# A change to a kernel

A Trainium2 kernel in raw Bass. Each change is traced through the code before it is run; then its result is given, and at the end why.

## The inputs

From the reference program:

~~~python
kernel_name = 'mk_conv_seq_d2_conv_nchw512_r4_376f6e'
~~~

The reference program's inputs, by name, type and shape:

~~~text
x: float32 [16, 128, 16, 16]
L0_conv_text_emb: float32 [192]
L0_conv_density_w: float32 [128]
L0_conv_density_b: float32 []
L0_conv_sparse_w: float32 [64, 128]
L0_conv_sparse_b: float32 [64]
L0_conv_text_w: float32 [64, 192]
L0_conv_text_b: float32 [64]
L0_conv_out_w: float32 [128, 64]
L0_conv_out_b: float32 [128]
L1_conv_Wq: float32 [16, 128]
L1_conv_bq: float32 [16]
L1_conv_Wk: float32 [16, 128]
L1_conv_bk: float32 [16]
L1_conv_Wv: float32 [128, 128]
L1_conv_bv: float32 [128]
L1_conv_gamma: float32 [1]
~~~

## The kernel

This version passes the check below.

~~~python
from contextlib import ExitStack
import concourse.bass as bass
from concourse import mybir
from concourse.alu_op_type import AluOpType as ALU
ACT = mybir.ActivationFunctionType
AX = mybir.AxisListType
F32 = mybir.dt.float32
BF16 = mybir.dt.bfloat16
U32 = mybir.dt.uint32
TOPK = 25
SIGMOID_IS_ONE = 16.635532
SIGMOID_IS_ZERO = -88.72284
TAKEN = -3.0e38
KEY_COPIES = [3, 3, 2]
def parameter_columns(C, E, T, D):
    widths = [("density_w", 1), ("density_b", 1), ("gamma", 1), ("bv", 1), ("out_b", 1), ("bqk", 1),
              ("wvT", C), ("wqkT", 2 * D), ("outwT", C), ("sparse_w", C), ("sparse_b", 1), ("text_b", 1),
              ("text_wT", 2 * E), ("emb", 2)]
    at, columns = 0, {}
    for name, width in widths:
        columns[name] = slice(at, at + width)
        at += width
    return columns, at
def sparse_fusion_attention(nc, x, params, E, T, D, out):
    B, C, H, W = x.shape
    HW = H * W
    QUAD = 32
    GB = 128 // QUAD
    G = B // GB
    PB = 2
    NP = B // PB
    JC = HW // 128
    NS = sum(KEY_COPIES)
    K = NS * D
    STACK_DMAS = 2 + len(KEY_COPIES)
    STACK_LOADS = [[0, 1], [2, 3]]
    HB = B // 2
    VC = C + 1
    assert C == 128 and 2 * D == QUAD and B == G * GB
    COLS, PAR_COLS = parameter_columns(C, E, T, D)
    PAR_EARLY = COLS["outwT"].start
    parts_dram = nc.dram_tensor("parts_dram", (3, D, 2, B, HW), BF16, kind="Internal").ap()
    part_write = parts_dram.rearrange("t d s b n -> t b (d s) n")
    part_read = parts_dram.rearrange("t d s b n -> s (t d) (b n)")
    x_view = x.rearrange("b c h w -> c b (h w)")
    out_view = out.rearrange("b c h w -> c b (h w)")
    with ExitStack() as ctx:
        def sb(name, shape, dt=F32):
            return ctx.enter_context(nc.sbuf_tensor(name, shape, dt))
        def sem(name):
            return ctx.enter_context(nc.semaphore(name))
        bank = [ctx.enter_context(nc.psum_tensor(f"bank{i}", [128, 512], F32)) for i in range(8)]
        def block_of(name, rows):
            return par[0:rows, COLS[name]]
        tok = sb("tok", [128, B, HW])
        fused = sb("fused", [128, B, HW])
        par = sb("par", [128, PAR_COLS])
        density_w_col, density_b_col = block_of("density_w", C), block_of("density_b", 128)
        gamma_col, bv_col, out_b_col = block_of("gamma", C), block_of("bv", C), block_of("out_b", C)
        bqk_col = block_of("bqk", 128)
        wvT_raw, wqkT, outwT = block_of("wvT", C), block_of("wqkT", C), block_of("outwT", E)
        sparse_rows = block_of("sparse_w", E)
        sparse_b_col, text_b_col = block_of("sparse_b", E), block_of("text_b", E)
        text_wT, emb_cols = block_of("text_wT", T // 2), block_of("emb", T // 2)
        wvT = sb("wvT", [C, C])
        gbv = sb("gbv", [C, 1])
        fuseT = sb("fuseT", [C, C])
        e_sum = sb("e_sum", [E, 1])
        c_col = sb("c_col", [C, 1])
        table_loader = sb("table_loader", [C, 1])
        dens_w = sb("dens_w", [C, 2, QUAD])
        ident = sb("ident", [128, 128])
        key_a = sb("key_a", [128, 2, HW])
        key_b = sb("key_b", [128, 2, HW])
        top8 = sb("top8", [128, 8])
        last8 = sb("last8", [128, 8])
        mask = sb("mask", [128, 2, HW], BF16)
        sel = sb("sel", [128, HB, 128], BF16)
        rem1 = sb("rem1", [128, 2, HW])
        parts = sb("parts", [128, G, 3, HW], BF16)
        q_stack = sb("q_stack", [K, B, HW], BF16)
        k_stack = sb("k_stack", [K, B, HW], BF16)
        val = sb("val", [128, B, JC, VC])
        ones = sb("ones", [128, 128], BF16)
        neg_max = sb("neg_max", [128, 2, JC])
        shift = sb("shift", [128, 2, JC, 128], BF16)
        ew = sb("ew", [128, 2, JC, HW])
        rsum = sb("rsum", [128, 2, JC])
        att = sb("att", [128, 2, JC, C])
        x_in = [sem(f"x_in{i}") for i in range(NP)]
        par_in = [sem("par_in0"), sem("par_in1")]
        dens_w_zero = sem("dens_w_zero")
        dens_w_ready = sem("dens_w_ready")
        ident_zero = sem("ident_zero")
        ident_ready = sem("ident_ready")
        sel_zero = sem("sel_zero")
        const_ready = sem("const_ready")
        wvT_ready = sem("wvT_ready")
        fuse_done = sem("fuse_done")
        fuse_ready = sem("fuse_ready")
        text_done = sem("text_done")
        text_ready = sem("text_ready")
        c_done = sem("c_done")
        c_ready = sem("c_ready")
        logits_done = sem("logits_done")
        keys_ready = sem("keys_ready")
        topk_step = sem("topk_step")
        mask_ready = sem("mask_ready")
        fused_done = sem("fused_done")
        fused_ready = sem("fused_ready")
        bcast_done = sem("bcast_done")
        tok_ready = sem("tok_ready")
        qk_done = sem("qk_done")
        qk_ready = sem("qk_ready")
        p0_ready = sem("p0_ready")
        r1_ready = sem("r1_ready")
        p1_ready = sem("p1_ready")
        p2_ready = sem("p2_ready")
        parts_out = [sem(f"parts_out{n}") for n in range(len(STACK_LOADS))]
        stack_in = [sem(f"stack_in{n}") for n in range(len(STACK_LOADS))]
        val_done = sem("val_done")
        val_ready = sem("val_ready")
        s_done = sem("s_done")
        max_ready = sem("max_ready")
        shift_ready = sem("shift_ready")
        st_done = sem("st_done")
        ew_ready = sem("ew_ready")
        att_done = sem("att_done")
        rsum_ready = sem("rsum_ready")
        att_ready = sem("att_ready")
        back_done = sem("back_done")
        res_ready = sem("res_ready")
        stored = sem("stored")
        block = ctx.enter_context(nc.Block())
        @block.sync
        def _(sp):
            sp.dma_start(par[:, 0:PAR_EARLY], params[:, 0:PAR_EARLY]).then_inc(par_in[0], 16)
            for i in range(NP):
                sp.dma_start(tok[:, PB * i:PB * (i + 1), :],
                             x_view[:, PB * i:PB * (i + 1), :]).then_inc(x_in[i], 16)
                if i == 0:
                    sp.dma_start(par[:, PAR_EARLY:], params[:, PAR_EARLY:]).then_inc(par_in[1], 16)
            for n, groups in enumerate(STACK_LOADS):
                for g in groups:
                    for t, ready in enumerate((p0_ready, p1_ready, p2_ready)):
                        sp.wait_ge(ready, g + 1)
                        sp.dma_start(part_write[t, GB * g:GB * (g + 1)], parts[:, g, t, :]
                                     ).then_inc(parts_out[n], 16)
                sp.wait_ge(parts_out[n], 16 * 3 * len(groups))
                lo, hi = GB * groups[0], GB * (groups[-1] + 1)
                queries, keys = part_read[0, :, HW * lo:HW * hi], part_read[1, :, HW * lo:HW * hi]
                chunk = HW * (hi - lo)
                loads = [(q_stack, slice(0, 6 * D), queries.unsqueeze(0).to_broadcast([2, 3 * D, chunk])),
                         (q_stack, slice(6 * D, K), queries[0:2 * D])]
                for part, copies in enumerate(KEY_COPIES):
                    first = D * sum(KEY_COPIES[:part])
                    loads.append((k_stack, slice(first, first + D * copies),
                                  keys[D * part:D * (part + 1)].unsqueeze(0).to_broadcast(
                                      [copies, D, chunk])))
                for stack, rows, source in loads:
                    sp.dma_start(stack[rows, lo:hi, :], source).then_inc(stack_in[n], 16)
            with sp.Fori(0, B) as b:
                sp.wait_ge(res_ready, b + 1)
                sp.dma_start(out_view[:, b, :], tok[:, b, :]).then_inc(stored, 16)
            sp.wait_ge(stored, 16 * B)
        @block.gpsimd
        def _(pool):
            pool.memset(sel[:], 0.0).then_inc(sel_zero, 1)
            pool.wait_ge(sel_zero, 1)
            sel_view = sel[:].rearrange("p (g j) n -> p g j n", j=GB)
            pool.affine_select(out=sel_view, in_=sel_view, compare_op=ALU.not_equal, fill=1.0, base=0,
                               pattern=[[-1, 2], [-QUAD, GB], [0, 128]], channel_multiplier=1)
            pool.memset(ones[:], 1.0)
            pool.memset(val[:, :, :, C:VC], 1.0).then_inc(const_ready, 1)
            pool.memset(ident[:], 0.0).then_inc(ident_zero, 1)
            pool.wait_ge(ident_zero, 1)
            pool.affine_select(out=ident[:], in_=ident[:], compare_op=ALU.not_equal, fill=1.0, base=0,
                               pattern=[[-1, 128]], channel_multiplier=1).then_inc(ident_ready, 1)
            for g in range(G):
                pool.wait_ge(p1_ready, g + 1)
                pool.tensor_tensor(parts[:, g, 2, :], rem1[:, g % 2, :], parts[:, g, 1, :], ALU.subtract
                                   ).then_inc(p2_ready, 1)
            def shift_step(b, s, reused):
                pool.wait_ge(max_ready, b + 1)
                if reused:
                    pool.wait_ge(st_done, b - 1)
                pool.tensor_tensor(shift[:, s], ident[:].unsqueeze(1).to_broadcast([128, JC, 128]),
                                   neg_max[:, s, :].unsqueeze(2).to_broadcast([128, JC, 128]),
                                   ALU.mult).then_inc(shift_ready, 1)
            pool.wait_ge(ident_ready, 1)
            shift_step(0, 0, False)
            shift_step(1, 1, False)
            with pool.Fori(1, B // 2) as i:
                shift_step(2 * i, 0, True)
                shift_step(2 * i + 1, 1, True)
        @block.scalar
        def _(act):
            act.wait_ge(par_in[0], 16)
            act.activation(table_loader[:], gamma_col, ACT.Exp)
            act.wait_ge(c_done, 1)
            act.activation(c_col[:], bank[7][:, 0:1], ACT.Identity, bias=out_b_col).then_inc(c_ready, 1)
            act.wait_ge(c_ready, 1)
            def fused_out(i):
                act.wait_ge(fused_done, i + 1)
                act.activation(fused[:, PB * i:PB * (i + 1), :],
                               bank[1 + i % 2][:].rearrange("p (b n) -> p b n", b=PB),
                               ACT.Identity, bias=c_col[:]).then_inc(fused_ready, 1)
            def first_part(g):
                act.wait_ge(qk_done, g + 1)
                act.activation(parts[:, g, 0, :], bank[5 + g % 2][:, 0:HW], ACT.Identity, bias=bqk_col
                               ).then_inc(p0_ready, 1)
            def second_part(g):
                act.wait_ge(r1_ready, g + 1)
                act.copy(parts[:, g, 1, :], rem1[:, g % 2, :]).then_inc(p1_ready, 1)
            def val_out(i):
                act.wait_ge(val_done, i + 1)
                act.copy(val[:, PB * i:PB * (i + 1), :, 0:C],
                         bank[7 * (1 - i % 2)][:].rearrange("p (b j n) -> p b j n", b=PB, j=JC)
                         ).then_inc(val_ready, 1)
            for i in range(4):
                fused_out(i)
            first_part(0)
            fused_out(4)
            second_part(0)
            first_part(1)
            fused_out(5)
            second_part(1)
            fused_out(6)
            fused_out(7)
            act.wait_ge(const_ready, 1)
            for i in range(NP // 2):
                val_out(i)
            first_part(2)
            second_part(2)
            val_out(4)
            first_part(3)
            second_part(3)
            val_out(5)
            def exp_step(b, s, reused):
                act.wait_ge(st_done, b + 1)
                if reused:
                    act.wait_ge(att_done, b - 1)
                act.activation(ew[:, s], bank[3 + s][:].rearrange("p (j n) -> p j n", j=JC), ACT.Exp
                               ).then_inc(ew_ready, 1)
            val_out(6)
            exp_step(0, 0, False)
            exp_step(1, 1, False)
            val_out(7)
            with act.Fori(1, B // 2) as i:
                exp_step(2 * i, 0, True)
                exp_step(2 * i + 1, 1, True)
        @block.vector
        def _(dve):
            steps = [0]
            def chain(ins):
                steps[0] += 1
                ins.then_inc(topk_step, 1)
                dve.wait_ge(topk_step, steps[0])
            dve.memset(dens_w[:], 0.0).then_inc(dens_w_zero, 1)
            dve.memset(last8[:], TAKEN)
            dve.wait_ge(dens_w_zero, 1)
            dve.wait_ge(par_in[0], 16)
            for g in range(2):
                last = dve.tensor_copy(dens_w[:, g, g:g + 1], density_w_col)
            last.then_inc(dens_w_ready, 1)
            dve.tensor_scalar(wvT[:], wvT_raw, gamma_col, None, ALU.mult)
            dve.tensor_tensor(gbv[:], bv_col, gamma_col, ALU.mult).then_inc(wvT_ready, 1)
            dve.wait_ge(par_in[1], 16)
            dve.wait_ge(text_done, 1)
            dve.tensor_scalar(e_sum[:], bank[7][0:E, 0:1], sparse_b_col, text_b_col, ALU.add, ALU.add
                              ).then_inc(text_ready, 1)
            dve.wait_ge(fuse_done, 1)
            dve.tensor_copy(fuseT[:], bank[6][:, 0:C]).then_inc(fuse_ready, 1)
            def token_step(i):
                pair = slice(PB * i, PB * (i + 1))
                dve.wait_ge(fused_ready, i + 1)
                dve.wait_ge(bcast_done, i + 1)
                dve.copy_predicated(tok[:, pair, :],
                                    bank[3 + i % 2][:].rearrange("p (b n) -> p b n", b=PB).bitcast(U32),
                                    fused[:, pair, :]).then_inc(tok_ready, 1)
            def remainder(g):
                dve.wait_ge(p0_ready, g + 1)
                if g >= 2:
                    dve.wait_ge(p2_ready, g - 1)
                dve.scalar_tensor_tensor(out=rem1[:, g % 2, :], in0=bank[5 + g % 2][:, 0:HW],
                                         scalar=bqk_col, in1=parts[:, g, 0, :],
                                         op0=ALU.add, op1=ALU.subtract).then_inc(r1_ready, 1)
            def keys_out(h):
                dve.wait_ge(logits_done, h + 1)
                chain(dve.tensor_scalar(key_b[:, h], bank[5 * h][:, 0:HW], density_b_col, SIGMOID_IS_ONE,
                                        ALU.add, ALU.min))
                dve.tensor_scalar(key_a[:, h], key_b[:, h], SIGMOID_IS_ZERO, None, ALU.max
                                  ).then_inc(keys_ready, 1)
                dve.wait_ge(keys_ready, h + 1)
            def top_k_round(h, r):
                keys, free = (key_a, key_b) if r % 2 == 0 else (key_b, key_a)
                chain(dve.max(top8[:], keys[:, h]))
                chain(dve.match_replace(out=free[:, h], in_to_replace=top8[:], in_values=keys[:, h],
                                        imm_value=TAKEN))
            def top_k_last(h):
                chain(dve.max(top8[:], key_b[:, h]))
                chain(dve.tensor_copy(last8[:, 0:TOPK % 8], top8[:, 0:TOPK % 8]))
                chain(dve.match_replace(out=key_a[:, h], in_to_replace=last8[:], in_values=key_b[:, h],
                                        imm_value=TAKEN))
                dve.tensor_scalar(mask[:, h], key_a[:, h], TAKEN, None, ALU.is_equal
                                  ).then_inc(mask_ready, 1)
            assert TOPK // 8 == 3
            keys_out(0)
            for r in range(3):
                top_k_round(0, r)
            top_k_last(0)
            keys_out(1)
            for i in range(NP // 2):
                token_step(i)
            remainder(0)
            top_k_round(1, 0)
            remainder(1)
            top_k_round(1, 1)
            top_k_round(1, 2)
            top_k_last(1)
            for i in range(NP // 2, NP):
                token_step(i)
            remainder(2)
            remainder(3)
            def max_step(b, s):
                dve.wait_ge(s_done, b + 1)
                dve.tensor_reduce(neg_max[:, s, :], bank[1 + s][:].rearrange("p (c n) -> p c n", c=JC),
                                  axis=AX.X, op=ALU.max, negate=True).then_inc(max_ready, 1)
            def norm_step(b, s):
                o = bank[5 + s][:].rearrange("p (c n) -> p c n", c=JC)
                dve.wait_ge(att_done, b + 1)
                dve.reciprocal(rsum[:, s, :], o[:, :, C]).then_inc(rsum_ready, 1)
                dve.wait_ge(rsum_ready, b + 1)
                dve.tensor_tensor(att[:, s], o[:, :, 0:C],
                                  rsum[:, s, :].unsqueeze(2).to_broadcast([128, JC, C]),
                                  ALU.mult).then_inc(att_ready, 1)
            def result_step(b, s):
                dve.wait_ge(back_done, b + 1)
                dve.scalar_tensor_tensor(out=tok[:, b, :], in0=bank[7 * (1 - s)][:, 0:HW],
                                         scalar=gbv[:], in1=tok[:, b, :],
                                         op0=ALU.add, op1=ALU.add).then_inc(res_ready, 1)
            dve.wait_ge(wvT_ready, 1)
            for b in range(4):
                max_step(b, b % 2)
            norm_step(0, 0)
            max_step(4, 0)
            norm_step(1, 1)
            result_step(0, 0)
            with dve.Fori(1, B // 2 - 2) as i:
                for s in range(2):
                    max_step(2 * i + s + 3, 1 - s)
                    norm_step(2 * i + s, s)
                    result_step(2 * i + s - 1, 1 - s)
            for b in range(B - 4, B):
                if b + 3 < B:
                    max_step(b + 3, (b + 3) % 2)
                norm_step(b, b % 2)
                result_step(b - 1, (b - 1) % 2)
            result_step(B - 1, (B - 1) % 2)
        @block.tensor
        def _(pe):
            def density(g):
                for j in range(GB):
                    if j % PB == 0:
                        pe.wait_ge(x_in[(GB * g + j) // PB], 16)
                    last = pe.matmul(bank[5 * (g // 2)][QUAD * j:QUAD * (j + 1), 0:HW],
                                     dens_w[:, g % 2, :], tok[:, GB * g + j, :],
                                     start=g % 2 == 0, stop=g % 2 == 1)
                if g % 2 == 1:
                    last.then_inc(logits_done, 1)
            def fuse(i):
                if i >= 2:
                    pe.wait_ge(fused_ready, i - 1)
                pe.matmul(bank[1 + i % 2][:], fuseT[:],
                          tok[:, PB * i:PB * (i + 1), :].rearrange("p b n -> p (b n)"),
                          start=True, stop=True).then_inc(fused_done, 1)
            pe.wait_ge(dens_w_ready, 1)
            density(0)
            pe.wait_ge(par_in[1], 16)
            for t in range(2):
                last = pe.matmul(bank[7][0:E, 0:1], text_wT[:, E * t:E * (t + 1)], emb_cols[:, t:t + 1],
                                 start=t == 0, stop=t == 1)
            last.then_inc(text_done, 1)
            pe.matmul(bank[6][:, 0:C], sparse_rows, outwT, start=True, stop=True).then_inc(fuse_done, 1)
            density(1)
            pe.wait_ge(text_ready, 1)
            pe.matmul(bank[7][:, 0:1], outwT, e_sum[:], start=True, stop=True).then_inc(c_done, 1)
            pe.wait_ge(fuse_ready, 1)
            fuse(0)
            density(2)
            density(3)
            fuse(1)
            fuse(2)
            def broadcast(i):
                if i >= 2:
                    pe.wait_ge(tok_ready, i - 1)
                for b in range(PB * i, PB * (i + 1)):
                    last = pe.matmul(bank[3 + i % 2][:, HW * (b % PB):HW * (b % PB + 1)],
                                     sel[:, b % HB, :], mask[:, b // HB], start=True, stop=True)
                last.then_inc(bcast_done, 1)
            def project(g):
                if g == 0:
                    pe.wait_ge(keys_ready, 2)
                if g >= 2:
                    pe.wait_ge(r1_ready, g - 1)
                for j in range(GB):
                    if j % PB == 0:
                        pe.wait_ge(tok_ready, (GB * g + j) // PB + 1)
                    last = pe.matmul(bank[5 + g % 2][QUAD * j:QUAD * (j + 1), 0:HW], wqkT,
                                     tok[:, GB * g + j, :], start=True, stop=True)
                last.then_inc(qk_done, 1)
            def values(i):
                if i == 0:
                    pe.wait_ge(c_ready, 1)
                    pe.wait_ge(wvT_ready, 1)
                if i >= 2:
                    pe.wait_ge(val_ready, i - 1)
                for c in range(PB * JC):
                    last = pe.matmul(bank[7 * (1 - i % 2)][:, 128 * c:128 * (c + 1)],
                                     tok[:, PB * i + c // JC, 128 * (c % JC):128 * (c % JC + 1)],
                                     wvT[:], start=True, stop=True)
                last.then_inc(val_done, 1)
            pe.wait_ge(const_ready, 1)
            pe.wait_ge(mask_ready, 1)
            broadcast(0)
            broadcast(1)
            fuse(3)
            broadcast(2)
            project(0)
            broadcast(3)
            fuse(4)
            project(1)
            fuse(5)
            fuse(6)
            fuse(7)
            values(0)
            values(1)
            pe.wait_ge(mask_ready, 2)
            broadcast(4)
            broadcast(5)
            values(2)
            broadcast(6)
            values(3)
            project(2)
            broadcast(7)
            values(4)
            project(3)
            values(5)
            def scores(b, s):
                for c in range(JC):
                    last = pe.matmul(bank[1 + s][:, HW * c:HW * (c + 1)],
                                     q_stack[:, b, 128 * c:128 * (c + 1)], k_stack[:, b, :],
                                     start=True, stop=True)
                last.then_inc(s_done, 1)
            def scores_transposed(b, s, reused):
                pe.wait_ge(shift_ready, b + 1)
                if reused:
                    pe.wait_ge(ew_ready, b - 1)
                sh = shift[:, s].rearrange("p c n -> p (c n)")
                pe.matmul(bank[3 + s][:], ones[:], sh.unsqueeze(1).to_broadcast([128, JC, HW]),
                          start=True, stop=False)
                for c in range(JC):
                    last = pe.matmul(bank[3 + s][:, HW * c:HW * (c + 1)],
                                     k_stack[:, b, 128 * c:128 * (c + 1)], q_stack[:, b, :],
                                     start=False, stop=c == JC - 1)
                last.then_inc(st_done, 1)
            def attend(b, s, reused):
                pe.wait_ge(ew_ready, b + 1)
                if reused:
                    pe.wait_ge(att_ready, b - 1)
                for c in range(JC):
                    for j in range(JC):
                        last = pe.matmul(bank[5 + s][:, HW * c:HW * c + VC],
                                         ew[:, s, j, 128 * c:128 * (c + 1)], val[:, b, j, :],
                                         start=j == 0, stop=j == JC - 1)
                last.then_inc(att_done, 1)
            def back(b, s, reused):
                pe.wait_ge(att_ready, b + 1)
                if reused:
                    pe.wait_ge(res_ready, b - 1)
                for c in range(JC):
                    last = pe.transpose(bank[7 * (1 - s)][:, 128 * c:128 * (c + 1)], att[:, s, c, :],
                                        ident[:])
                last.then_inc(back_done, 1)
            def step(b, s):
                scores_transposed(b + 1, 1 - s, True)
                scores(b + 3, 1 - s)
                attend(b, s, True)
                back(b - 1, 1 - s, True)
            pe.wait_ge(stack_in[0], 16 * STACK_DMAS)
            pe.wait_ge(fused_ready, NP)
            scores(0, 0)
            scores(1, 1)
            values(6)
            scores_transposed(0, 0, False)
            scores(2, 0)
            scores_transposed(1, 1, False)
            scores(3, 1)
            values(7)
            pe.wait_ge(r1_ready, G)
            pe.wait_ge(val_ready, NP - 2)
            attend(0, 0, False)
            scores_transposed(2, 0, True)
            scores(4, 0)
            attend(1, 1, False)
            pe.wait_ge(val_ready, NP)
            pe.wait_ge(ident_ready, 1)
            back(0, 0, False)
            with pe.Fori(1, HB // 2 - 2) as i:
                step(2 * i, 0)
                step(2 * i + 1, 1)
            step(HB - 4, 0)
            pe.wait_ge(stack_in[1], 16 * STACK_DMAS)
            step(HB - 3, 1)
            with pe.Fori(HB // 2 - 1, B // 2 - 2) as i:
                step(2 * i, 0)
                step(2 * i + 1, 1)
            step(B - 4, 0)
            for b in range(B - 3, B):
                if b + 1 < B:
                    scores_transposed(b + 1, (b + 1) % 2, True)
                attend(b, b % 2, True)
                back(b - 1, (b - 1) % 2, True)
            back(B - 1, 1, True)
_OUTS = [((16, 128, 16, 16), 'float32')]
def kernel(x, L0_conv_text_emb, L0_conv_density_w, L0_conv_density_b, L0_conv_sparse_w, L0_conv_sparse_b,
           L0_conv_text_w, L0_conv_text_b, L0_conv_out_w, L0_conv_out_b, L1_conv_Wq, L1_conv_bq, L1_conv_Wk,
           L1_conv_bk, L1_conv_Wv, L1_conv_bv, L1_conv_gamma):
    import numpy as _np
    import concourse.bacc as _bacc
    from concourse import mybir as _mybir
    from concourse.bass_utils import run_bass_kernel_spmd as _run
    C, E, T, D = x.shape[1], L0_conv_sparse_w.shape[0], L0_conv_text_w.shape[1], L1_conv_Wq.shape[0]
    columns, width = parameter_columns(C, E, T, D)
    params = _np.zeros((128, width), _np.float32)
    a = _np.asarray
    params[:, columns["density_w"]] = a(L0_conv_density_w)[:, None]
    params[:, columns["density_b"]] = a(L0_conv_density_b)
    params[:, columns["gamma"]] = a(L1_conv_gamma)[0]
    params[:, columns["bv"]] = a(L1_conv_bv)[:, None]
    params[:, columns["out_b"]] = a(L0_conv_out_b)[:, None]
    for row in range(0, 128, 2 * D):
        params[row:row + 2 * D:2, columns["bqk"]] = a(L1_conv_bq)[:, None]
        params[row + 1:row + 2 * D:2, columns["bqk"]] = a(L1_conv_bk)[:, None]
    params[:, columns["wvT"]] = a(L1_conv_Wv).T
    first = columns["wqkT"].start
    params[:, first:first + 2 * D:2] = a(L1_conv_Wq).T
    params[:, first + 1:first + 2 * D:2] = a(L1_conv_Wk).T
    params[0:E, columns["outwT"]] = a(L0_conv_out_w).T
    params[0:E, columns["sparse_w"]] = a(L0_conv_sparse_w)
    params[0:E, columns["sparse_b"]] = a(L0_conv_sparse_b)[:, None]
    params[0:E, columns["text_b"]] = a(L0_conv_text_b)[:, None]
    for t in range(2):
        first = columns["text_wT"].start + E * t
        params[0:T // 2, first:first + E] = a(L0_conv_text_w)[:, T // 2 * t:T // 2 * (t + 1)].T
        params[0:T // 2, columns["emb"].start + t] = a(L0_conv_text_emb)[T // 2 * t:T // 2 * (t + 1)]
    nc = _bacc.Bacc("TRN2", target_bir_lowering=False, num_devices=1)
    arrays = {"in_x_dram": _np.ascontiguousarray(x), "in_params_dram": params}
    ins = [nc.dram_tensor(name, v.shape, _mybir.dt.from_np(v.dtype), kind="ExternalInput").ap()
           for name, v in arrays.items()]
    outs = [nc.dram_tensor(f"out_{i}_dram", shape, _mybir.dt.from_np(_np.dtype(dtype)), kind="ExternalOutput").ap()
            for i, (shape, dtype) in enumerate(_OUTS)]
    sparse_fusion_attention(nc, *ins, E, T, D, *outs)
    r = _run(nc, [arrays], core_ids=[0])
    got = tuple(r.results[0][f"out_{i}_dram"] for i in range(len(_OUTS)))
    return got[0]
~~~

## The check

Each version is built for the chip and then run in the instruction-level simulator with its race detector on. The run must end, and the outputs must be finite and agree with the reference within bounds. A version can fail by a data race, a semaphore race, a deadlock, NaN or inf, wrong values, a read of memory that it has not written, or a refusal by the build. The simulator fills memory that was never written with NaN and refuses most reads of bytes that still belong to an earlier tile. The race detector takes semaphore waits and drains, with what follows from them, as order. Queue order serves between TensorE's matmuls and transposes, except in the row-tile case below; on another engine it does not order a compute instruction's write after an earlier compute instruction's read, whatever the distance. It also counts as data races, when nothing orders them, two engines on one PSUM bank and 32-partition quadrant, reads included; two matmuls from different row tiles of one tiling mode into one bank and quadrant; and two Pool instructions in which different Q7 cores both read or both write the same 16 partitions, the cores being counted from each operand's start partition. A wait on an engine's compute instruction covers its earlier compute instructions. Most reads of SBUF or PSUM bytes last written under another tensor's name are refused, padding included.

## Change 1, to the kernel above

~~~diff
--- before.py
+++ after.py
@@ -11,7 +11,7 @@
 SIGMOID_IS_ONE = 16.635532
 SIGMOID_IS_ZERO = -88.72284
 TAKEN = -3.0e38
-KEY_COPIES = [3, 3, 2]
+KEY_COPIES = [3, 2, 1]
 def parameter_columns(C, E, T, D):
     widths = [("density_w", 1), ("density_b", 1), ("gamma", 1), ("bv", 1), ("out_b", 1), ("bqk", 1),
               ("wvT", C), ("wqkT", 2 * D), ("outwT", C), ("sparse_w", C), ("sparse_b", 1), ("text_b", 1),
@@ -31,12 +31,12 @@
     NP = B // PB
     JC = HW // 128
     NS = sum(KEY_COPIES)
-    K = NS * D
-    STACK_DMAS = 2 + len(KEY_COPIES)
+    KP = NS * D
+    STACK_DMAS = 2 * len(KEY_COPIES)
     STACK_LOADS = [[0, 1], [2, 3]]
     HB = B // 2
     VC = C + 1
-    assert C == 128 and 2 * D == QUAD and B == G * GB
+    assert C == 128 and 2 * D == QUAD and B == G * GB and KP + QUAD == 128
     COLS, PAR_COLS = parameter_columns(C, E, T, D)
     PAR_EARLY = COLS["outwT"].start
     parts_dram = nc.dram_tensor("parts_dram", (3, D, 2, B, HW), BF16, kind="Internal").ap()
@@ -78,12 +78,11 @@
         sel = sb("sel", [128, HB, 128], BF16)
         rem1 = sb("rem1", [128, 2, HW])
         parts = sb("parts", [128, G, 3, HW], BF16)
-        q_stack = sb("q_stack", [K, B, HW], BF16)
-        k_stack = sb("k_stack", [K, B, HW], BF16)
+        q_stack = sb("q_stack", [128, B, HW], BF16)
+        k_stack = sb("k_stack", [128, B, HW], BF16)
         val = sb("val", [128, B, JC, VC])
-        ones = sb("ones", [128, 128], BF16)
-        neg_max = sb("neg_max", [128, 2, JC])
-        shift = sb("shift", [128, 2, JC, 128], BF16)
+        neg_max = sb("neg_max", [128, 2, JC, QUAD], BF16)
+        ident16 = sb("ident16", [128, 128], BF16)
         ew = sb("ew", [128, 2, JC, HW])
         rsum = sb("rsum", [128, 2, JC])
         att = sb("att", [128, 2, JC, C])
@@ -95,6 +94,7 @@
         ident_ready = sem("ident_ready")
         sel_zero = sem("sel_zero")
         const_ready = sem("const_ready")
+        shift_const = sem("shift_const")
         wvT_ready = sem("wvT_ready")
         fuse_done = sem("fuse_done")
         fuse_ready = sem("fuse_ready")
@@ -122,6 +122,7 @@
         val_ready = sem("val_ready")
         s_done = sem("s_done")
         max_ready = sem("max_ready")
+        shift_done = sem("shift_done")
         shift_ready = sem("shift_ready")
         st_done = sem("st_done")
         ew_ready = sem("ew_ready")
@@ -149,16 +150,13 @@
                 sp.wait_ge(parts_out[n], 16 * 3 * len(groups))
                 lo, hi = GB * groups[0], GB * (groups[-1] + 1)
                 queries, keys = part_read[0, :, HW * lo:HW * hi], part_read[1, :, HW * lo:HW * hi]
-                chunk = HW * (hi - lo)
-                loads = [(q_stack, slice(0, 6 * D), queries.unsqueeze(0).to_broadcast([2, 3 * D, chunk])),
-                         (q_stack, slice(6 * D, K), queries[0:2 * D])]
                 for part, copies in enumerate(KEY_COPIES):
                     first = D * sum(KEY_COPIES[:part])
-                    loads.append((k_stack, slice(first, first + D * copies),
-                                  keys[D * part:D * (part + 1)].unsqueeze(0).to_broadcast(
-                                      [copies, D, chunk])))
-                for stack, rows, source in loads:
-                    sp.dma_start(stack[rows, lo:hi, :], source).then_inc(stack_in[n], 16)
+                    rows = slice(first, first + D * copies)
+                    sp.dma_start(q_stack[rows, lo:hi, :], queries[0:D * copies]).then_inc(stack_in[n], 16)
+                    sp.dma_start(k_stack[rows, lo:hi, :],
+                                 keys[D * part:D * (part + 1)].unsqueeze(0).to_broadcast(
+                                     [copies, D, HW * (hi - lo)])).then_inc(stack_in[n], 16)
             with sp.Fori(0, B) as b:
                 sp.wait_ge(res_ready, b + 1)
                 sp.dma_start(out_view[:, b, :], tok[:, b, :]).then_inc(stored, 16)
@@ -170,29 +168,22 @@
             sel_view = sel[:].rearrange("p (g j) n -> p g j n", j=GB)
             pool.affine_select(out=sel_view, in_=sel_view, compare_op=ALU.not_equal, fill=1.0, base=0,
                                pattern=[[-1, 2], [-QUAD, GB], [0, 128]], channel_multiplier=1)
-            pool.memset(ones[:], 1.0)
             pool.memset(val[:, :, :, C:VC], 1.0).then_inc(const_ready, 1)
             pool.memset(ident[:], 0.0).then_inc(ident_zero, 1)
             pool.wait_ge(ident_zero, 1)
             pool.affine_select(out=ident[:], in_=ident[:], compare_op=ALU.not_equal, fill=1.0, base=0,
                                pattern=[[-1, 128]], channel_multiplier=1).then_inc(ident_ready, 1)
+            pool.wait_ge(ident_ready, 1)
+            pool.tensor_copy(ident16[:], ident[:]).then_inc(shift_const, 1)
+            pool.wait_ge(shift_const, 1)
+            pool.memset(neg_max[:], 0.0).then_inc(shift_const, 1)
+            pool.wait_ge(shift_const, 2)
+            pool.memset(k_stack[KP:128], 1.0).then_inc(shift_const, 1)
+            pool.wait_ge(shift_const, 3)
             for g in range(G):
                 pool.wait_ge(p1_ready, g + 1)
                 pool.tensor_tensor(parts[:, g, 2, :], rem1[:, g % 2, :], parts[:, g, 1, :], ALU.subtract
                                    ).then_inc(p2_ready, 1)
-            def shift_step(b, s, reused):
-                pool.wait_ge(max_ready, b + 1)
-                if reused:
-                    pool.wait_ge(st_done, b - 1)
-                pool.tensor_tensor(shift[:, s], ident[:].unsqueeze(1).to_broadcast([128, JC, 128]),
-                                   neg_max[:, s, :].unsqueeze(2).to_broadcast([128, JC, 128]),
-                                   ALU.mult).then_inc(shift_ready, 1)
-            pool.wait_ge(ident_ready, 1)
-            shift_step(0, 0, False)
-            shift_step(1, 1, False)
-            with pool.Fori(1, B // 2) as i:
-                shift_step(2 * i, 0, True)
-                shift_step(2 * i + 1, 1, True)
         @block.scalar
         def _(act):
             act.wait_ge(par_in[0], 16)
@@ -242,13 +233,23 @@
                     act.wait_ge(att_done, b - 1)
                 act.activation(ew[:, s], bank[3 + s][:].rearrange("p (j n) -> p j n", j=JC), ACT.Exp
                                ).then_inc(ew_ready, 1)
+            def shift_out(b, s):
+                act.wait_ge(shift_done, b + 1)
+                act.copy(q_stack[KP:128, b, :], bank[1 + s][KP:128, 0:HW]).then_inc(shift_ready, 1)
+            shift_out(0, 0)
             val_out(6)
+            shift_out(1, 1)
             exp_step(0, 0, False)
+            shift_out(2, 0)
             exp_step(1, 1, False)
             val_out(7)
-            with act.Fori(1, B // 2) as i:
-                exp_step(2 * i, 0, True)
-                exp_step(2 * i + 1, 1, True)
+            shift_out(3, 1)
+            with act.Fori(1, B // 2 - 1) as i:
+                for s in range(2):
+                    exp_step(2 * i + s, s, True)
+                    shift_out(2 * i + s + 2, s)
+            exp_step(B - 2, 0, True)
+            exp_step(B - 1, 1, True)
         @block.vector
         def _(dve):
             steps = [0]
@@ -324,7 +325,7 @@
             remainder(3)
             def max_step(b, s):
                 dve.wait_ge(s_done, b + 1)
-                dve.tensor_reduce(neg_max[:, s, :], bank[1 + s][:].rearrange("p (c n) -> p c n", c=JC),
+                dve.tensor_reduce(neg_max[:, s, :, 0], bank[1 + s][:].rearrange("p (c n) -> p c n", c=JC),
                                   axis=AX.X, op=ALU.max, negate=True).then_inc(max_ready, 1)
             def norm_step(b, s):
                 o = bank[5 + s][:].rearrange("p (c n) -> p c n", c=JC)
@@ -340,6 +341,7 @@
                                          scalar=gbv[:], in1=tok[:, b, :],
                                          op0=ALU.add, op1=ALU.add).then_inc(res_ready, 1)
             dve.wait_ge(wvT_ready, 1)
+            dve.wait_ge(shift_const, 3)
             for b in range(4):
                 max_step(b, b % 2)
             norm_step(0, 0)
@@ -449,20 +451,23 @@
             def scores(b, s):
                 for c in range(JC):
                     last = pe.matmul(bank[1 + s][:, HW * c:HW * (c + 1)],
-                                     q_stack[:, b, 128 * c:128 * (c + 1)], k_stack[:, b, :],
+                                     q_stack[0:KP, b, 128 * c:128 * (c + 1)], k_stack[0:KP, b, :],
                                      start=True, stop=True)
                 last.then_inc(s_done, 1)
+            def shift(b, s):
+                pe.wait_ge(max_ready, b + 1)
+                for c in range(JC):
+                    last = pe.matmul(bank[1 + s][KP:128, 128 * c:128 * (c + 1)], neg_max[:, s, c, :],
+                                     ident16[:], start=True, stop=True)
+                last.then_inc(shift_done, 1)
             def scores_transposed(b, s, reused):
                 pe.wait_ge(shift_ready, b + 1)
                 if reused:
                     pe.wait_ge(ew_ready, b - 1)
-                sh = shift[:, s].rearrange("p c n -> p (c n)")
-                pe.matmul(bank[3 + s][:], ones[:], sh.unsqueeze(1).to_broadcast([128, JC, HW]),
-                          start=True, stop=False)
                 for c in range(JC):
                     last = pe.matmul(bank[3 + s][:, HW * c:HW * (c + 1)],
                                      k_stack[:, b, 128 * c:128 * (c + 1)], q_stack[:, b, :],
-                                     start=False, stop=c == JC - 1)
+                                     start=True, stop=True)
                 last.then_inc(st_done, 1)
             def attend(b, s, reused):
                 pe.wait_ge(ew_ready, b + 1)
@@ -487,18 +492,24 @@
                 scores(b + 3, 1 - s)
                 attend(b, s, True)
                 back(b - 1, 1 - s, True)
+                shift(b + 3, 1 - s)
             pe.wait_ge(stack_in[0], 16 * STACK_DMAS)
             pe.wait_ge(fused_ready, NP)
+            pe.wait_ge(shift_const, 3)
             scores(0, 0)
             scores(1, 1)
             values(6)
+            shift(0, 0)
+            shift(1, 1)
             scores_transposed(0, 0, False)
             scores(2, 0)
             scores_transposed(1, 1, False)
             scores(3, 1)
+            shift(2, 0)
             values(7)
             pe.wait_ge(r1_ready, G)
             pe.wait_ge(val_ready, NP - 2)
+            shift(3, 1)
             attend(0, 0, False)
             scores_transposed(2, 0, True)
             scores(4, 0)
@@ -506,6 +517,7 @@
             pe.wait_ge(val_ready, NP)
             pe.wait_ge(ident_ready, 1)
             back(0, 0, False)
+            shift(4, 0)
             with pe.Fori(1, HB // 2 - 2) as i:
                 step(2 * i, 0)
                 step(2 * i + 1, 1)
~~~

### Trace

1. The diff, hunk by hunk.
 - `KEY_COPIES` becomes [3, 2, 1], so `NS` is 6.
 - `K` becomes `KP` = 96; `STACK_DMAS` = 6; a new assert requires `KP + QUAD == 128`.
 - `q_stack` and `k_stack` get 128 rows. `ones` and `shift` go. `neg_max` becomes bf16 [128, 2, 2, 32]. `ident16` is new.
 - Semaphores `shift_const` and `shift_done` are new.
 - The SP stack loads are rewritten.
 - Pool loses the `ones` memset and `shift_step`, and gains a copy and two memsets.
 - ACT gains `shift_out`, from banks 1 and 2, partitions 96:128, into `q_stack[KP:128]`.
 - DVE writes column 0 of `neg_max` after waiting on `shift_const`.
 - PE: `scores` uses 96 rows, `shift` is new, `scores_transposed` drops its seed matmul, and the startup and `step` gain `shift` calls.

2. Stack loads. With D = 16, part 0 fills rows 0:48 (q0,q1,q2 against three copies of k0). Part 1 fills 48:80 (q0,q1 against k1), and part 2 fills 80:96 (q0 against k2). Each part issues two DMAs, so each `stack_in[n]` ends at 96 = 16*6. Source and destination counts agree: for part 2, 16 rows of 2048 against [1, 16, 2048]. The dropped products are q2·k1 and q1·k2, each about 2^-24 of the leading one with bf16 parts, so the bounds are not threatened.

3. Is the shift algebra right? `shift` computes out[m, n] = sum over k of neg_max[k, m]*ident16[k, n] = neg_max[n, m]. Partition 96 receives the negated maximum of query n; partitions 97 to 127 receive the zeros of the memset columns. Trips c = 0 and 1 fill columns 0:128 and 128:256, exactly what `shift_out` copies. Rows 96:128 of `k_stack` are 1.0, so `scores_transposed` adds one bf16 maximum per query. The copy is exact, since the value is already bf16. The rounding offset is common to one query's keys and cancels against `rsum`. The arithmetic holds.

4. Operand legality. `neg_max[:, s, c, :]` and `ident16` are both bf16, K = 128, M = 32, output at partition 96; `density` writes there with the same shape of tile. `scores` contracts over 96 rows from partition 0. ACT may read PSUM and write bf16 to SBUF. Pool touches only SBUF. The DVE output is a bf16 SBUF column with step 32. Its operation is `ALU.max`, which selects a value and sums nothing, so a low-precision accumulation check has little to object to. The Trainium skill does not say how a builder treats a narrow max output; a small doubt remains.

5. Who writes each new byte first? `ident16` is copied after `wait_ge(ident_ready, 1)`, `neg_max` is memset at count 2, and `k_stack[KP:128]` at count 3. PE waits `shift_const, 3` before `scores(0, 0)` and DVE waits 3 before `max_step(0, 0)`. Only Pool increments it, each increment followed by its own wait, so no value is ambiguous.
   Does the memset at start partition 96 run on other Q7 cores than its neighbours? The Trainium skill, in the GPSIMD reference, says consecutive Pool instructions are no barrier between cores. The waits at 2 and 3 stand on both sides, and a wait covers earlier Pool work. No unfinished neighbour exists.

6. Removed waits. `shift_step` waited on `max_ready` and `st_done`. The first now sits in PE `shift`; the second guarded `shift`, a buffer that is gone. The `ones` memset carried no increment, and `const_ready` on the `val` memset remains.

7. Bank 1+s, first trips. `shift(0, 0)` overwrites quadrant 3 of bank 1 after `max_ready` ≥ 1, when DVE has read scores 0. ACT reads after `shift_done` ≥ 1. `scores(2, 0)` rewrites bank 1 after `scores_transposed(0, 0)`, which waits `shift_ready` ≥ 1, so ACT has finished. `max_step(2, 0)` then reads after `s_done` ≥ 3. In bank 2, `scores(3, 1)` follows `scores_transposed(1, 1)`, which waits for 2.
   Middle trip, `step(6, 0)`: `scores_transposed(7, 1)` waits `shift_ready` ≥ 8; `scores(9, 1)` writes bank 2, last read by `shift_out(7, 1)`, the eighth increment; `shift(9, 1)` waits `max_ready` ≥ 10. Last, `step(12, 0)`: `scores(15, 1)` follows `shift_ready` ≥ 14. No two engines overlap there. The Trainium skill's PSUM page makes a bank and quadrant the unit of collision, reads included, and these waits cover the whole bank.

8. Can `max_step(b)` overwrite `neg_max[:, s]` while `shift(b-2, s)` still reads it? For b = 5, DVE needs `s_done` ≥ 6 from `scores(5)` in `step(2, 0)`. `shift(3, 1)` is earlier on PE, and the Trainium skill's TensorE page has matmuls complete in program order. That increment covers the read, as does `shift_ready` ≥ 4 one call before.

9. Other PSUM banks. `scores_transposed(0, 0)` writes bank 3, read earlier by DVE in `token_step`; PE's `max_ready` ≥ 1 follows all token steps on DVE. Banks 1 and 2 were read by `fused_out`, and PE waits `fused_ready` ≥ 8. Both start=True matmuls of `scores_transposed` use disjoint columns without accumulation, so clearing bits loses nothing. ACT writes each `q_stack[96:128, b]` once, disjoint from the DMA rows 0:96, and PE reads after `shift_ready` ≥ b+1.

10. Deadlock, startup. PE: scores 0 and 1, values 6, shift 0 and 1, st 0, scores 2, st 1, scores 3, shift 2, values 7, shift 3, attend 0, st 2, scores 4, attend 1, back 0, shift 4. ACT: out 0, val 6, out 1, exp 0, out 2, exp 1, val 7, out 3, exp 2, out 4, exp 3. Out 2 needs shift 2, which needs max 2, which needs scores 2, after st 0 and out 0: no return edge. `val_ready` ≥ 8 needs only shift 2, st 1 and values 7, all earlier on PE. Max 4 follows norm 0, which needs attend 0, ahead of shift 4. Max 5 follows result 0, whose back 0 is ahead of `step(2, 0)`.

11. Deadlock, steady state and end. ACT exp b needs st b from step b-1 and attend b-2; out b+2 needs the shift ending step b-1. Attend b in step b then has its exp. DVE max b+3 follows result b-2, whose back is in step b-1, before shift b+3. Steps run 2 to 12, so shifts 5 to 15 are issued; with 0 to 4 that makes 16. ACT's loop, i = 1 to 6, does exps 2 to 13 and outs 4 to 15, then exps 14 and 15. The counts close.

12. Weighing. No fault was found. The riskiest new access is PE's rewrite of bank 1+s while ACT reads quadrant 3; `pe.wait_ge(shift_ready, b + 1)` before each later `scores` closes it. The residual doubt is the builder's view of the bf16 `tensor_reduce` output. The forecast is a pass.

Verdict before the run: it passes the check (chance of passing: 85 in 100).

### Result

The version passed the check.

## Why change 1 passed

A near version failed with a data race:

~~~text
RaceCondition: Serialization hazard (Pool instruction with Q7 core 0 writing SBUF partitions 96-111 then Pool instruction with Q7 core 6 writing SBUF partitions 96-111): the earlier instruction is Pool instruction #13 and engine Pool is only synchronized with Pool instructions through #12 when the current instruction issues; two Q7 cores both reading, or both writing, the same 16 SBUF partitions at the same time can corrupt data and hang the Pool engine (seen on trn2 hardware). Make the Pool engine wait for the earlier instruction's completion before it issues the current one.
Earlier instruction:
[cut]
~~~

From that version to this one:

~~~diff
--- before.py
+++ after.py
@@ -180,4 +180,5 @@
             pool.wait_ge(shift_const, 2)
             pool.memset(k_stack[KP:128], 1.0).then_inc(shift_const, 1)
+            pool.wait_ge(shift_const, 3)
             for g in range(G):
                 pool.wait_ge(p1_ready, g + 1)
~~~

The easiest place to break was the new `pool.memset(k_stack[KP:128], 1.0)`. KP is 96, and the check counts Q7 cores from the operand's start partition, so core 0 writes partitions 96-111 there. The next Pool instruction, the `ALU.subtract` `tensor_tensor` into `parts[:, g, 2, :]`, starts at partition 0, so core 6 writes those same partitions. The check counts two Pool instructions in which different cores write the same 16 partitions as a race, though the buffers differ.

The line that keeps it right is `pool.wait_ge(shift_const, 3)`: Pool waits for the memset's completion before it issues the subtract. `pool.wait_ge(p1_ready, g + 1)` cannot replace it, because ACT's `second_part` does not depend on that memset. PE and DVE do wait for `shift_const` 3, but nothing that leads to `second_part(0)` passes through those waits.

The near version lacks only that one line. Its message names core 0 and then core 6 writing 96-111, with Pool synchronized only through #12 while #13 is the earlier instruction. The pair's text is cut, but #13 is this memset: no other Pool instruction in the code has an output that starts at partition 96, as core 0 on 96-111 requires. On the other side, `pool.wait_ge(shift_const, 2)` orders the `neg_max` memset before it.

The waits traced on banks 1 and 2 hold as well. The chip was not run.

The trace in hindsight. The forecast was right. Step 5 decided it: it asked about the memset at start partition 96 and closed the question with the waits at 2 and 3 on both sides, the later of which is the line the near version lacks. It did not work out the core pair, core 0 against core 6. Step 12 then ranked the bank 1+s rewrite as riskiest; the near run shows the Pool neighbour broke first.

The recounts hold: 6 loads per `stack_in` semaphore (three for each stack), 96 rows, steps 2 to 12, 16 shifts, and exps 2 to 13 with outs 4 to 15 in ACT's loop. 

The result settles, for this build, step 4's doubt about the bf16 `tensor_reduce` output, and in the simulator step 2's claim that the dropped products stay within bounds.

To carry over. When a change adds a Pool instruction whose operand starts at a partition other than 0, count the Q7 cores from that start and check that a completion wait or a drain stands between it and each Pool neighbour where different cores both read or both write the same 16 partitions, even in other buffers.
